# A change to a kernel

A Trainium2 kernel in raw Bass. Each change is traced through the code before it is run; then its result is given, and at the end why.

## The inputs

The reference program's inputs, by name, type and shape:

~~~text
L0_attn_hidden_states: float32 [2, 1024, 512]
L0_attn_Wq: float32 [384, 512]
L0_attn_Wk: float32 [384, 512]
L0_attn_Wv: float32 [384, 512]
L0_attn_Wo: float32 [512, 384]
L0_attn_Wb: float32 [6, 512]
L0_attn_Wa: float32 [6, 512]
L0_attn_Wg: float32 [384, 512]
L0_attn_conv_q: float32 [384, 4]
L0_attn_conv_k: float32 [384, 4]
L0_attn_conv_v: float32 [384, 4]
L0_attn_o_norm_w: float32 [64]
L0_attn_A_log: float32 [6]
L0_attn_dt_bias: float32 [6]
L0_ffn_gate_W_packed: int32 [4096, 256]
L0_ffn_gate_scales: float32 [4096, 16]
L0_ffn_up_W_packed: int32 [4096, 256]
L0_ffn_up_scales: float32 [4096, 16]
L0_ffn_down_W_packed: int32 [512, 2048]
L0_ffn_down_scales: float32 [512, 128]
L1_attn_wq_d: float32 [512, 64]
L1_attn_wkv_d: float32 [512, 64]
L1_attn_wq_u: float32 [64, 256]
L1_attn_wk_u: float32 [64, 256]
L1_attn_wv_u: float32 [64, 512]
L1_attn_wo: float32 [512, 512]
L1_ffn_w_gate: float32 [512, 2048]
L1_ffn_w_up: float32 [512, 2048]
L1_ffn_w_down: float32 [2048, 512]
~~~

## The kernel

This version passes the check below. Parts that the changes do not touch are left out, as marked.

~~~python
from contextlib import ExitStack
import numpy as np
import concourse.bass as bass
from concourse import mybir
F32 = mybir.dt.float32
F32R = mybir.dt.float32r
F16 = mybir.dt.float16
BF16 = mybir.dt.bfloat16
I32 = mybir.dt.int32
ALU = mybir.AluOpType
ACT = mybir.ActivationFunctionType
AX = mybir.AxisListType
P = 128
BATCH, SEQ, DIM = 2, 1024, 512
TOKENS = BATCH * SEQ
TILES = TOKENS // P
KT = DIM // P
TB = 512
# ... lines 19 to 22 left out
    def __init__(self, nc, prefix, give_back=False):
        self.nc, self.prefix, self.stack = nc, prefix, ExitStack()
# ... lines 25 to 33 left out
    def sb(self, name, shape, dt=F32):
        return self.stack.enter_context(self.nc.sbuf_tensor(f"{self.prefix}_{name}", shape, dt))
    def ps(self, name, shape, dt=F32):
        return self.stack.enter_context(self.nc.psum_tensor(f"{self.prefix}_{name}", shape, dt))
    def sem(self, name):
        self.sems.append(self.nc.alloc_semaphore(name=f"{self.prefix}_{name}"))
        return self.sems[-1]
# ... lines 41 to 50 left out
def normalise(nc, prefix, stream, ident, feat_hi, feat_lo, feature_tiles, arrivals=None,
              prefetch=None):
    with Scope(nc, prefix) as s:
# ... lines 54 to 57 left out
        BUFFERS = 4
        normed = s.sb("normed", [P, BUFFERS, DIM])
        turned = [s.ps(f"turned{b}", [P, KT, P]) for b in range(BUFFERS)]
# ... lines 61 to 63 left out
        hi_done, lo_done = s.sem("hi_done"), s.sem("lo_done")
# ... lines 65 to 100 left out
            def low(i, b):
                dve.wait_ge(hi_done, i + 1)
                cols = bass.ts(i, P)
                dve.tensor_tensor(feat_lo[:, :, cols], turned[b][:], feat_hi[:, :, cols].bitcast(F32),
                                  ALU.subtract).then_inc(lo_done, 1)
# ... lines 106 to 142 left out
    words, scale, loaded = staging
    sp.dma_start(words[:], codes[bass.ds(group, 1), :, :].rearrange("g p c -> (g p) c")).then_inc(loaded, 16)
    src = scales[bass.ds(group, 1), :, :]
    rows = bass.AP(tensor=src.tensor, offset=src.offset,
                   ap=[[FP4_COLS, P // 16], [0, 16], [1, FP4_COLS]])
    sp.dma_start(scale[:], rows).then_inc(loaded, 16)
def nvfp4_feed_forward(nc, stream, feat_hi, feat_lo, codes, scales, staging):
    words, scale, loaded = staging
# ... lines 151 to 317 left out
KEY = HEADS0 * HEAD_DIM0
CT = KEY // P
CHUNK = P
CHUNKS = SEQ // CHUNK
# ... lines 322 to 332 left out
def project_conv(nc, feat_hi, feat_lo, w_qkv, conv_w, qkv, prefetch):
    with Scope(nc, "pc") as s:
# ... lines 335 to 339 left out
        rows = [s.sb(f"rows{q}", [P, BATCH, SEQ]) for q in range(3)]
# ... lines 341 to 369 left out
        def _(act):
# ... lines 371 to 379 left out
            def body(tile, first, last):
                for q in range(3):
# ... lines 382 to 385 left out
                    for blk in range(BLOCKS):
                        act.wait_ge(product_done, 4 * n + blk + 13)
                        b, half = divmod(blk, SEQ // TB)
# ... lines 389 to 399 left out
        def _(dve):
# ... lines 401 to 407 left out
            def body(tile, last):
                for q in range(3):
# ... lines 410 to 414 left out
                    row = rows[q][:]
                    for i in range(CONV):
                        at = 3 * CONV * tile + CONV * q + i
                        tap = taps[:, bass.ds(at, 1)]
                        src = padded[:, q, :, i:i + SEQ]
# ... lines 420 to 444 left out
def gates_and_decays(nc, feat_hi, feat_lo, w32, rows, arrived, gate, beta, decay):
    with Scope(nc, "gd") as s:
# ... lines 447 to 490 left out
        def _(dve):
# ... lines 492 to 499 left out
            def weight(i):
                dve.wait_ge(silu_done, i + 1)
                row = gate[:, bass.ds(i, 1), 0:KEY]
# ... lines 503 to 528 left out
            spread = rate[:].rearrange("p (o h) -> p o h", o=1).broadcast_to([P, TILES, HEADS0])
# ... lines 530 to 532 left out
def delta_rule(nc, stream, ident, mask, hidden, qkv, beta, decay, w_out):
    with Scope(nc, "dr", give_back=True) as s:
# ... lines 535 to 574 left out
        turned, sums_done, dlog_done, fm_turned, kk_done, qk_done, t0_turned = (
            s.sem(x) for x in ("turned", "sums_done", "dlog_done", "fm_turned", "kk_done", "qk_done", "t0_turned"))
        y_ps, z_ps, w_ps, u_ps, o_ps, state_ps, o_turned, out_ps = (
# ... lines 578 to 581 left out
        summed, normed, scaled, small, a_done, att_done, tt_done, y_done, t_done = (
# ... lines 583 to 610 left out
        def _(sp):
            sp.dma_start(w32, w_out.rearrange("(k p) n -> p k n", p=P)).then_inc(arrived, 16)
            def load(c):
                for b in range(BATCH):
                    cols = slice(b * SEQ + c * CHUNK, b * SEQ + (c + 1) * CHUNK)
                    sp.dma_start(raw[c % 2][:, b], qkv[:, :, cols].rearrange("i p t -> p i t")).then_inc(raw_in[c % 2], 16)
            load(0)
            for c in range(CHUNKS):
# ... lines 619 to 622 left out
                for b in range(BATCH):
                    sp.wait_ge(gated, 2 * c + b + 1)
                    rows = hidden[(b * CHUNKS + c) * P:(b * CHUNKS + c + 1) * P, :]
# ... lines 626 to 713 left out
        def _(dve):
# ... lines 715 to 733 left out
            def add_output(c):
                dve.wait_ge(residual_in, 32 * c + 32)
                for b in range(BATCH):
                    dve.wait_ge(out_ps, 2 * c + b + 1)
                    row = stream[:, tile_of(b, c), :]
                    bank = banks[6 + b][:].rearrange("p (o n) -> p o n", o=1)
                    dve.tensor_tensor(row, row, bank, ALU.add).then_inc(written, 1)
            def chunk(c, first):
# ... lines 742 to 790 left out
                for b in range(BATCH):
                    dve.wait_ge(u_ps, 2 * c + b + 1)
                    own = slice(HEADS0 * b, HEADS0 * (b + 1))
# ... lines 794 to 818 left out
                for b in range(BATCH):
                    row = o_n[:, b:b + 1, :]
# ... lines 821 to 827 left out
        def _(pe):
# ... lines 829 to 843 left out
            def chunk(c, pair, u, first):
# ... lines 845 to 878 left out
                for kind, done in ((0, kk_done), (1, qk_done)):
                    pe.wait_ge(fm_done, 6 * c + 6)
                    for i in (0, 1, 2, 3, 4, 5, 6, 7, 8, 10, 9, 11):
# ... lines 882 to 888 left out
                        if i in (6, 7, 11):
                            last.then_inc(done, 1)
# ... lines 891 to 971 left out
def delta_attention(nc, stream, ident, mask, arrivals, hidden, w_qkv, conv_w, w_gate, head_rows, w_out):
    with Scope(nc, "da") as keep:
        qkv = nc.dram_tensor("qkv", (3 * CT, P, TOKENS), F32).ap()
        beta, decay = keep.sb("beta", [P, TILES, HEADS0]), keep.sb("decay", [P, TILES, HEADS0])
        with Scope(nc, "daf") as f:
# ... lines 977 to 983 left out
            project_conv(nc, feat_hi, feat_lo, w_qkv, conv_w, qkv, gate_loads)
            gates_and_decays(nc, feat_hi, feat_lo, gate_w, gate_rows, gate_in, stream, beta, decay)
        delta_rule(nc, stream, ident, mask, hidden, qkv, beta, decay, w_out)
HEADS1, HALF, HEAD_DIM1, LATENT = 16, 16, 32, 64
# ... lines 988 to 994 stand in the diff
        wd32 = s.sb("wd32", [P, KT, P])
        wv32 = s.sb("wv32", [P, DIM])
        wd_hi, wd_lo = s.sb("wd_hi", [P, KT, P], F32R), s.sb("wd_lo", [P, KT, P], F32R)
        wv_hi, wv_lo = s.sb("wv_hi", [P, DIM], F32R), s.sb("wv_lo", [P, DIM], F32R)
        lat_ps = [s.ps(f"lat{b}", [P, TB]) for b in range(2)]
        val_ps = [s.ps(f"val{b}", [P, DIM]) for b in range(2)]
        arrived = s.sem("arrived")
# ... lines 1002 to 1013 stand in the diff
            sp.dma_start(wv32[KV, :], w_value).then_inc(arrived, 16)
        @block.scalar
        def _(act):
            act.wait_ge(arrived, 32)
            act.copy(wd_hi[:], wd32[:]).then_inc(w_hi_done, 1)
            act.copy(wv_hi[KV, :], wv32[KV, :]).then_inc(w_hi_done, 1)
            for b in range(BLOCKS):
                act.wait_ge(lat_done, b + 1)
# ... lines 1022 to 1029 stand in the diff
            dve.tensor_tensor(wd_lo[:], wd32[:], wd_hi[:].bitcast(F32), ALU.subtract).then_inc(w_lo_done, 1)
            dve.tensor_tensor(wv_lo[KV, :], wv32[KV, :], wv_hi[KV, :].bitcast(F32),
                              ALU.subtract).then_inc(w_lo_done, 1)
            for b in range(BLOCKS):
                dve.wait_ge(hi_done, b + 1)
# ... lines 1035 to 1044 stand in the diff
            pe.wait_ge(w_lo_done, 2)
            for b in range(BLOCKS):
                if b >= 2:
                    pe.wait_ge(lo_done, b - 1)
                cols = slice(b * TB, (b + 1) * TB)
                for kt in range(KT):
                    last = matmul3(pe, lat_ps[b % 2][:], wd_hi[:, kt, :], wd_lo[:, kt, :],
                                   feat_hi[:, kt, cols], feat_lo[:, kt, cols], kt == 0, kt == KT - 1)
                last.then_inc(lat_done, 1)
            for i in range(TILES):
# ... lines 1055 to 1065 stand in the diff
        tables = s.sb("tables", [P, 2, SEQ])
        part = s.sb("part", [P, 4, SEQ])
        rot = s.sb("rot", [P, 2, SEQ])
        rot_hi, rot_lo = s.sb("rot_hi", [P, 2, SEQ], F32R), s.sb("rot_lo", [P, 2, SEQ], F32R)
        product = [s.ps(f"product{b}", [P, 2, TB]) for b in range(4)]
        arrived, wu_hi_done, wu_lo_done = s.sem("arrived"), s.sem("wu_hi_done"), s.sem("wu_lo_done")
# ... lines 1072 to 1078 stand in the diff
                body(n, n // QUADS, n % QUADS)
        @block.sync
# ... lines 1081 to 1094 stand in the diff
        def _(pe):
            pe.sem_inc(proj_done, 4)
            pe.wait_ge(wu_lo_done, 1)
            def body(n, b, quad):
# ... lines 1099 to 1108 left out
        def _(dve):
            dve.wait_ge(wu_hi_done, 1)
            dve.tensor_tensor(wu_lo[:], wu32[:], wu_hi[:].bitcast(F32), ALU.subtract).then_inc(wu_lo_done, 1)
            dve.sem_inc(part_done, 4)
            def low(n):
                dve.wait_ge(rot_hi_done, n + 1)
                dve.tensor_tensor(rot_lo[:, n % 2, :], rot[:, n % 2, :], rot_hi[:, n % 2, :].bitcast(F32),
                                  ALU.subtract).then_inc(rot_lo_done, 1)
# ... lines 1117 to 1128 left out
        def _(pool):
            def body(n, b, quad):
                pool.wait_ge(part_done, 2 * n + 6)
                pool.wait_ge(stored[quad % 2], 32 * (QUADS // 2 * b + quad // 2) + 32)
                pool.tensor_tensor(rot[:, quad % 2, :], part[:, 2 * (n % 2), :], part[:, 2 * (n % 2) + 1, :], ALU.add).then_inc(rot_done, 1)
            passes(pool, body)
        @block.scalar
        def _(act):
            act.wait_ge(arrived, 32)
            act.copy(wu_hi[:], wu32[:]).then_inc(wu_hi_done, 1)
            def body(n, b, quad):
# ... lines 1140 to 1179 stand in the diff
                body(n, False, False)
# ... lines 1181 to 1356 stand in the diff
                scores = k_scores if prologue and t % 2 else q_scores
                if not prologue:
                    pe.wait_ge(max_done, T * g + t)
                elif T * g + t >= 2:
                    pe.wait_ge(max_done, T * g + t - 1)
                for half in range(2):
                    last = pe.matmul(scores[:, half, :], q_stack[j][:, t * P:(t + 1) * P],
                                     k_stack[j][:, half * TB:(half + 1) * TB], start=True, stop=True)
                last.then_inc(a_done, 1)
# ... lines 1366 to 1376 stand in the diff
                    last = pe.matmul(k_scores[:, half, :], k_stack[j][:, t * P:(t + 1) * P],
                                     q_stack[j][:, half * TB:(half + 1) * TB], start=True, stop=True)
                last.then_inc(b_done, 1)
# ... lines 1380 to 1407 stand in the diff
                    g = QUAD * n + j
                    early = first and j == 0
                    for t in range(T):
                        ahead, tile = divmod(t + AHEAD, T)
                        if t == 5 and not early:
                            if not (last and j == QUAD - 1):
                                pe.wait_ge(top_copied, g + 2)
# ... lines 1415 to 1425 left out
            turn_top(0, 0, True)
            for t in range(AHEAD - T):
                query_scores(1, 0, 1, t, True)
            pe.wait_ge(max_done, AHEAD)
# ... lines 1430 to 1438 stand in the diff
        w_hi, w_lo = s.sb("w_hi", [P, kts, DIM], F32R), s.sb("w_lo", [P, kts, DIM], F32R)
        source = s.sb("source", [P, 2, width])
# ... lines 1441 to 1447 stand in the diff
        block = s.block()
# ... lines 1449 to 1455 stand in the diff
                with pool.Fori(0, QTILES // 2) as pair:
                    for b in range(2):
                        tile = 2 * pair + b
                        pool.wait_ge(turned_done, QTILES * sequence + tile + 1)
                        src = mixed[:, bass.ts(sequence, QUADS), bass.ds(tile, 1), :].rearrange("p q o d -> p (q o) d")
                        pool.tensor_copy(source[:, b, :].rearrange("p (q d) -> p q d", q=QUADS), src)\
                            .then_inc(source_done, 1)
        @block.scalar
        def _(act):
            act.wait_ge(arrived, 16)
            act.copy(w_hi[:], w32[:]).then_inc(w_hi_done, 1)
            with act.Fori(0, TILES // 4) as i:
                for b in range(4):
                    act.wait_ge(turned_done, 4 * i + b + 3)
                    act.wait_ge(out_done, 4 * i + b + 1)
                    act.copy(x_hi[:, b], turned[b][:]).then_inc(hi_done, 1)
        @block.vector
        def _(dve):
            dve.wait_ge(w_hi_done, 1)
            dve.tensor_tensor(w_lo[:], w32[:], w_hi[:].bitcast(F32), ALU.subtract).then_inc(w_lo_done, 1)
            dve.sem_inc(lo_done, 4)
            dve.sem_inc(added, 2)
            def low(i, b):
                dve.wait_ge(hi_done, i + 1)
                dve.tensor_tensor(x_lo[:, b], turned[b][:], x_hi[:, b].bitcast(F32),
                                  ALU.subtract).then_inc(lo_done, 1)
            def add(i, b):
                dve.wait_ge(out_done, i + 5)
                tile = stream[:, bass.ds(i, 1), :]
                dve.tensor_tensor(tile, tile, out_ps[b % 2][:], ALU.add).then_inc(added, 1)
            def body(i, last):
                for pair in range(2):
                    for b in (2 * pair, 2 * pair + 1):
                        if not (last and pair):
                            low(4 * i + b + 2, (b + 2) % 4)
                    for b in (2 * pair, 2 * pair + 1):
# ... lines 1492 to 1498 stand in the diff
        @block.tensor
        def _(pe):
            pe.sem_inc(turned_done, 2)
            pe.sem_inc(out_done, 4)
            pe.wait_ge(w_lo_done, 1)
            def turn(i, b):
                pe.wait_ge(source_done, i + 1)
                pe.wait_ge(lo_done, i + 1)
# ... lines 1507 to 1509 left out
            def product(i, b):
                pe.wait_ge(lo_done, i + 5)
# ... lines 1512 to 1515 left out
                last.then_inc(out_done, 1)
# ... lines 1517 to 1522 left out
                        product(4 * i + b, b)
            for b in range(2):
                turn(b, b)
            with pe.Fori(0, TILES // 4 - 1) as i:
# ... lines 1527 to 1547 stand in the diff
def load_sparse(sp, staged, arrived, weights, group, part):
    sp.dma_start(staged[part % 2][:], weights[group, part]).then_inc(arrived[part], 16)
def sparse_feed_forward(nc, stream, feat_hi, feat_lo, weights, staged, arrived, out):
    with Scope(nc, "sp") as s:
        WIDE = 4 * DIM
# ... lines 1553 to 1572 left out
        def _(sp):
            def load(group, part):
                load_sparse(sp, staged, arrived, weights, group, part)
# ... lines 1576 to 1584 left out
            for tb in range(BLOCKS):
                sp.wait_ge(added, SUB * (BLOCKS * (SPARSE_GROUPS - 1) + tb + 2))
                rows = out[tb * TB:(tb + 1) * TB, :].rearrange("(i p) d -> p i d", p=P)
                sp.dma_start(rows, stream[:, tb * SUB:(tb + 1) * SUB, :]).then_inc(stored, 16)
            sp.wait_ge(stored, 16 * BLOCKS)
        @block.vector
        def _(dve):
# ... lines 1592 to 1594 left out
            def low_weights(g, part):
                dve.wait_ge(w_hi_done, 3 * g + part + 1)
                dve.tensor_tensor(w_lo[part][:], staged[part % 2][:], w_hi[part][:].bitcast(F32),
                                  ALU.subtract).then_inc(w_lo_done, 1)
            def add(n, tb):
                for j in range(SUB):
                    dve.wait_ge(down_done, SUB * (n + 1) + j + 1)
                    tile = stream[:, tb * SUB + j, :]
                    dve.tensor_tensor(tile, tile, down_ps[j][:], ALU.add).then_inc(added, 1)
            def body(g, first, last):
                for tb in range(BLOCKS):
# ... lines 1606 to 1616 left out
                    for a, at in ((0, 0), (1, 3), (2, 5)):
                        count = 3 - a
# ... lines 1619 to 1638 left out
                    dve.tensor_tensor(h_lo[:], hidden[:], h_hi[:].bitcast(F32), ALU.subtract).then_inc(h_lo_done, 1)
# ... lines 1640 to 1680 left out
        def _(pe):
# ... lines 1682 to 1697 left out
            def down(n, g, tb):
# ... lines 1699 to 1701 left out
                for j in range(SUB):
                    pe.wait_ge(added, SUB * n + j + 1)
                    rows = slice(j * P, (j + 1) * P)
# ... lines 1705 to 1720 left out
def four_sublayers(nc, hidden, ident_in, masks_in, w_qkv, conv_w, w_gate, head_rows, w_out0, codes, scales,
                   w_down1, w_value1, w_up1, cos_sin, w_out1, w_sparse, out):
    with Scope(nc, "k") as s:
        stream = s.sb("stream", [P, TILES, DIM])
        ident = s.sb("ident", [P, P])
        arrived = [s.sem(f"arrived{q}") for q in range(BLOCKS)]
        constants_in = s.sem("constants_in")
        with Scope(nc, "l0") as l0:
            mask = l0.sb("mask", [P, N_MASKS, P])
            with nc.Block() as block:
                @block.sync
                def _(sp):
                    for q in range(BLOCKS):
                        rows = hidden[q * TB:(q + 1) * TB, :].rearrange("(i p) d -> p i d", p=P)
# ... lines 1735 to 1755 left out
def rotary_tables():
    inverse = (1.0 / 10000.0 ** (np.arange(0, HALF, 2, dtype=np.float32) / HALF)).astype(np.float32)
# ... lines 1758 to 1773 left out
def nvfp4_layout(x):
    def rows(a):
# ... lines 1776 to 1787 left out
        at = slice(side * LATENT, (side + 1) * LATENT)
        for which, cols in enumerate((w, w[..., swapped])):
# ... lines 1790 to 1820 left out
~~~

## The check

Each version is built for the chip and then run in the instruction-level simulator with its race detector on. The run must end, and the outputs must be finite and agree with the reference within bounds. A version can fail by a data race, a semaphore race, a deadlock, NaN or inf, wrong values, a read of memory that it has not written, or a refusal by the build. The simulator fills memory that was never written with NaN and refuses most reads of bytes that still belong to an earlier tile.

## Change 1, to the kernel above

~~~diff
--- before.py
+++ after.py
@@ -988,7 +988,6 @@
 QUAD = 4
 QUADS = HEADS1 // QUAD
 QTILES = SEQ // P
-PARKED = 4 * SEQ // DIM
 STACK = 4 * HALF
 def latents(nc, feat_hi, feat_lo, w_down, w_value, lat_hi, lat_lo, values):
     with Scope(nc, "lat") as s:
@@ -1002,12 +1001,12 @@
         w_hi_done, w_lo_done = s.sem("w_hi_done"), s.sem("w_lo_done")
         lat_done, val_done = s.sem("lat_done"), s.sem("val_done")
         hi_done, lo_done = s.sem("hi_done"), s.sem("lo_done")
-        val_hi_done, val_lo_done = s.sem("val_hi_done"), s.sem("val_lo_done")
+        val_copied = s.sem("val_copied")
         block = s.block()
         KV = slice(LATENT, 2 * LATENT)
-        def values_of(i, half):
+        def values_of(i):
             b, tile = divmod(i, QTILES)
-            return values[:, QUADS * b:QUADS * (b + 1), tile, :, half * HEAD_DIM1:(half + 1) * HEAD_DIM1]
+            return values[:, QUADS * b:QUADS * (b + 1), tile, :, :]
         @block.sync
         def _(sp):
             sp.dma_start(wd32[:], w_down.rearrange("(k p) n -> p k n", p=P)).then_inc(arrived, 16)
@@ -1022,8 +1021,8 @@
                 act.copy(lat_hi[:, b * TB:(b + 1) * TB], lat_ps[b % 2][:]).then_inc(hi_done, 1)
             for i in range(TILES):
                 act.wait_ge(val_done, i + 1)
-                act.copy(values_of(i, 0), val_ps[i % 2][:].rearrange("p (q h d) -> p q h d", q=QUADS, h=QUAD))\
-                   .then_inc(val_hi_done, 1)
+                act.copy(values_of(i), val_ps[i % 2][:].rearrange("p (q h d) -> p q h d", q=QUADS, h=QUAD))\
+                   .then_inc(val_copied, 1)
         @block.vector
         def _(dve):
             dve.wait_ge(w_hi_done, 2)
@@ -1035,10 +1034,6 @@
                 cols = slice(b * TB, (b + 1) * TB)
                 dve.tensor_tensor(lat_lo[:, cols], lat_ps[b % 2][:], lat_hi[:, cols].bitcast(F32),
                                   ALU.subtract).then_inc(lo_done, 1)
-            for i in range(TILES):
-                dve.wait_ge(val_hi_done, i + 1)
-                dve.tensor_tensor(values_of(i, 1), val_ps[i % 2][:].rearrange("p (q h d) -> p q h d", q=QUADS, h=QUAD),
-                                  values_of(i, 0).bitcast(F32), ALU.subtract).then_inc(val_lo_done, 1)
         @block.tensor
         def _(pe):
             pe.wait_ge(w_hi_done, 2)
@@ -1055,11 +1050,11 @@
                 if i % SUB == 0:
                     pe.wait_ge(lo_done, i // SUB + 1)
                 if i >= 2:
-                    pe.wait_ge(val_lo_done, i - 1)
+                    pe.wait_ge(val_copied, i - 1)
                 cols = slice(i * P, (i + 1) * P)
                 matmul3(pe, val_ps[i % 2][:], lat_hi[KV, cols], lat_lo[KV, cols], wv_hi[KV, :], wv_lo[KV, :],
                         True, True).then_inc(val_done, 1)
-def rotated_heads(nc, lat_hi, lat_lo, w_up, cos_sin, rotated, parked_space, parked):
+def rotated_heads(nc, lat_hi, lat_lo, w_up, cos_sin, rotated):
     with Scope(nc, "rot") as s:
         wu32 = s.sb("wu32", [P, QUADS, 2 * P])
         wu_hi, wu_lo = s.sb("wu_hi", [P, QUADS, 2 * P], F32R), s.sb("wu_lo", [P, QUADS, 2 * P], F32R)
@@ -1072,7 +1067,6 @@
         proj_done, part_done, rot_done = s.sem("proj_done"), s.sem("part_done"), s.sem("rot_done")
         rot_hi_done, rot_lo_done = s.sem("rot_hi_done"), s.sem("rot_lo_done")
         stored = [s.sem(f"stored{x}") for x in range(2)]
-        parked_done = s.sem("parked_done")
         block = s.block()
         def passes(engine, body):
             for n in range(BATCH * QUADS):
@@ -1081,14 +1075,12 @@
         def _(sp):
             sp.dma_start(wu32[:], w_up.rearrange("q p n -> p q n")).then_inc(arrived, 16)
             sp.dma_start(tables[:], cos_sin).then_inc(arrived, 16)
-            sp.dma_start(parked, parked_space).then_inc(parked_done, 16)
             for x in range(2):
                 sp.sem_inc(stored[x], 32)
             for n in range(BATCH * QUADS):
                 for which, half, done in ((0, rot_hi, rot_hi_done), (1, rot_lo, rot_lo_done)):
                     sp.wait_ge(done, n + 1)
                     sp.dma_start(rotated[n, which], half[:, n % 2, :].bitcast(F32)).then_inc(stored[n % 2], 16)
-            sp.wait_ge(parked_done, 16)
             for x in range(2):
                 sp.wait_ge(stored[x], 32 * BATCH * QUADS // 2 + 32)
         @block.tensor
@@ -1140,40 +1132,48 @@
                 act.wait_ge(rot_done, n + 1)
                 act.copy(rot_hi[:, quad % 2, :], rot[:, quad % 2, :]).then_inc(rot_hi_done, 1)
             passes(act, body)
-OUT_ROWS = 2 * HEAD_DIM1 + 1
-OUT_COLS = OUT_ROWS + 1
-LOW_POOL = 768
+SPLIT = 768
+PROBS = QTILES
+OUT_ROWS = 2 * HEAD_DIM1 + 2
+OUT_COLS = HEAD_DIM1 + 1
 AHEAD = QTILES + 4
 BEHIND = 3
-def softmax_heads(nc, ident, values, rotated, parked_space, mixed):
+def softmax_heads(nc, ident, values, rotated, mixed):
     with Scope(nc, "att") as s:
         q_stack = [s.sb(f"q_stack{j}", [P, SEQ], F32R) for j in range(QUAD)]
         k_stack = [s.sb(f"k_stack{j}", [P, SEQ], F32R) for j in range(QUAD)]
         top = [s.sb(f"top{b}", [P, STACK + QTILES]) for b in range(2)]
-        top_rows = s.sb("top_rows", [P, P])
-        head_values = s.sb("head_values", [P, 2, QTILES, P], F32R)
-        probs = parked_space.rearrange("p i d -> p (i d)").rearrange("p (t n) -> p t n", t=4)
-        p_hi, p_lo = s.sb("p_hi", [P, 4, SEQ], F32R), s.sb("p_lo", [P, 4, SEQ], F32R)
-        out_t = s.sb("out_t", [P, 2, TB])
+        top_rows = s.sb("top_rows", [P, P], F32R)
+        split_values = s.sb("split_values", [P, 2, QTILES, P], F32R)
+        whole_values = s.sb("whole_values", [P, 2, QTILES, P])
+        probs = s.sb("probs", [P, PROBS, SEQ])
+        p_hi, p_lo = s.sb("p_hi", [P, 4, SPLIT], F32R), s.sb("p_lo", [P, 4, SPLIT], F32R)
+        out_t = s.sb("out_t", [P, SEQ])
+        fold = s.sb("fold", [P, OUT_COLS])
         inverse = s.sb("inverse", [P, QTILES])
-        parts = s.sb("parts", [P, 2, QTILES, HEAD_DIM1])
         q_scores, k_scores = s.ps("q_scores", [P, 2, TB]), s.ps("k_scores", [P, 2, TB])
-        out_ps = [s.ps(f"out{b}", [P, TB]) for b in range(2)]
-        turned = s.ps("turned", [P, 2, TB])
+        out_first, out_rest = s.ps("out_first", [P, TB]), s.ps("out_rest", [P, 2, TB])
+        turned = s.ps("turned", [P, TB])
         loaded = [s.sem(f"loaded{j}") for j in range(QUAD)]
         ones_done = s.sem("ones_done")
-        a_done, max_done, top_turned, top_done = (s.sem(x) for x in ("a_done", "max_done", "top_turned", "top_done"))
-        b_done, exp_done, hi_done, lo_dve, lo_pool = (s.sem(x) for x in ("b_done", "exp_done", "hi_done", "lo_dve", "lo_pool"))
-        top_copied = s.sem("top_copied")
-        values_ready, out_done, copied_act, copied_dve = (s.sem(x) for x in ("values_ready", "out_done", "copied_act", "copied_dve"))
-        out_turned, inverse_done, parts_done, mixed_done = (s.sem(x) for x in ("out_turned", "inverse_done", "parts_done", "mixed_done"))
+        a_done, max_done, top_turned, top_copied, top_done = (
+            s.sem(x) for x in ("a_done", "max_done", "top_turned", "top_copied", "top_done"))
+        b_done, exp_done, hi_done, lo_done = (s.sem(x) for x in ("b_done", "exp_done", "hi_done", "lo_done"))
+        v_hi_done, v_lo_done, v_whole_done = (s.sem(x) for x in ("v_hi_done", "v_lo_done", "v_whole_done"))
+        out_done, copied_act, copied_dve = (s.sem(x) for x in ("out_done", "copied_act", "copied_dve"))
+        out_turned, inverse_done, mixed_done = (s.sem(x) for x in ("out_turned", "inverse_done", "mixed_done"))
         block = s.block()
         PASSES = BATCH * QUADS
+        HEADS = QUAD * PASSES
         TURN = 4
-        SPREADS = ((0, 3), (3, 6), (6, 8))
         T = QTILES
         TOP = slice(STACK, STACK + T)
-        ZEROS = slice(P - P // 4, P - P // 4 + T)
+        TOP_ROW = slice(STACK, STACK + 1)
+        ZERO_ROW = slice(P - P // 4, P - P // 4 + 1)
+        REST = TB // 2
+        ONES_MADE = 11 + 3 * QUAD
+        def values_of(n, j):
+            return values[:, bass.ds(n, 1), :, j, :].rearrange("p o t d -> p (o t) d")
         def passes(engine, body):
             body(0, True, False)
             with engine.Fori(1, PASSES - 1) as n:
@@ -1181,176 +1181,167 @@
             body(PASSES - 1, False, True)
         @block.sync
         def _(sp):
-            sp.wait_ge(ones_done, 5 + 3 * QUAD)
-            for n in range(PASSES):
-                for j in range(QUAD):
-                    if n:
-                        sp.wait_ge(b_done, T * (QUAD * (n - 1) + j + 1))
-                    for first, dst, which, copies in ((0, q_stack[j], 0, 0), (0, q_stack[j], 1, 0),
-                                                      (LATENT, k_stack[j], 0, P * SEQ), (LATENT, k_stack[j], 1, P * SEQ)):
-                        at = rotated[n, 0 if copies else which, first + HALF * j:first + HALF * (j + 1), :]
-                        src = bass.AP(tensor=at.tensor, offset=at.offset, ap=[[copies, 2], [SEQ, HALF], [1, SEQ]])
-                        rows = slice(which * STACK // 2, (which + 1) * STACK // 2)
-                        sp.dma_start(dst[rows, :].bitcast(F32), src).then_inc(loaded[j], 16)
-                    sp.dma_start(q_stack[j][TOP, :].bitcast(F32), k_stack[j][ZEROS, :].bitcast(F32)).then_inc(loaded[j], 16)
+            sp.wait_ge(ones_done, ONES_MADE)
+            def load(n, j):
+                for first, dst, which, copies in ((0, q_stack[j], 0, 0), (0, q_stack[j], 1, 0),
+                                                  (LATENT, k_stack[j], 0, P * SEQ), (LATENT, k_stack[j], 1, P * SEQ)):
+                    at = rotated[n, 0 if copies else which, first + HALF * j:first + HALF * (j + 1), :]
+                    src = bass.AP(tensor=at.tensor, offset=at.offset, ap=[[copies, 2], [SEQ, HALF], [1, SEQ]])
+                    rows = slice(which * STACK // 2, (which + 1) * STACK // 2)
+                    sp.dma_start(dst[rows, :].bitcast(F32), src).then_inc(loaded[j], 16)
+                sp.dma_start(q_stack[j][TOP_ROW, :].bitcast(F32), k_stack[j][ZERO_ROW, :].bitcast(F32))\
+                  .then_inc(loaded[j], 16)
+            def place_top(g):
+                sp.wait_ge(top_copied, g + 1)
+                row = q_stack[g % QUAD][TOP_ROW, :].rearrange("r (t q) -> r t q", t=T)
+                sp.dma_start(row.bitcast(F32), top_rows[TOP, :].bitcast(F32)).then_inc(top_done, 16)
+            for j in range(QUAD):
+                load(0, j)
+            place_top(0)
+            for g in range(HEADS):
+                if g + 1 < HEADS:
+                    place_top(g + 1)
+                if g + QUAD < HEADS:
+                    sp.wait_ge(b_done, T * (g + 1))
+                    load(g // QUAD + 1, g % QUAD)
         @block.gpsimd
         def _(pool):
-            def low(n, j, t):
-                at = T * (QUAD * n + j) + t
+            def low(at, slot, buffer):
                 pool.wait_ge(hi_done, at + 1)
-                pool.tensor_tensor(p_lo[:, t % 4, 0:LOW_POOL], probs[:, t % 4, 0:LOW_POOL],
-                                   p_hi[:, t % 4, 0:LOW_POOL].bitcast(F32), ALU.subtract).then_inc(lo_pool, 1)
-            def add_parts(n, j):
-                g = QUAD * n + j
-                pool.wait_ge(parts_done, 2 * g + 2)
-                dst = mixed[:, bass.ds(n, 1), :, HEAD_DIM1 * j:HEAD_DIM1 * (j + 1)].rearrange("p o t d -> p (o t) d")
-                pool.tensor_tensor(dst, parts[:, 0], parts[:, 1], ALU.add).then_inc(mixed_done, 1)
+                pool.tensor_tensor(p_lo[:, buffer, :], probs[:, slot, 0:SPLIT],
+                                   p_hi[:, buffer, :].bitcast(F32), ALU.subtract).then_inc(lo_done, 1)
+            def low_values(g, n, j):
+                pool.wait_ge(v_hi_done, g + 1)
+                pool.tensor_tensor(split_values[:, j % 2, :, HEAD_DIM1:2 * HEAD_DIM1], values_of(n, j),
+                                   split_values[:, j % 2, :, 0:HEAD_DIM1].bitcast(F32),
+                                   ALU.subtract).then_inc(v_lo_done, 1)
+            pool.wait_ge(ones_done, ONES_MADE)
+            low_values(0, 0, 0)
             def body(n, first, last):
                 for j in range(QUAD):
+                    g = QUAD * n + j
                     for t in range(T):
-                        low(n, j, t)
-                        if t == 4 and not (first and j < 2):
-                            add_parts(n + (j - 2) // QUAD, (j - 2) % QUAD)
+                        low(T * g + t, t, t % 4)
+                        if t == 5 and not (last and j == QUAD - 1):
+                            low_values(g + 1, n + (j + 1) // QUAD, (j + 1) % QUAD)
             passes(pool, body)
-            for j in (QUAD - 2, QUAD - 1):
-                add_parts(PASSES - 1, j)
         @block.scalar
         def _(act):
             act.preload_act_table(ACT.Exp)
+            def high_values(g, n, j, first):
+                if not first:
+                    act.wait_ge(out_done, T * (g - 1))
+                act.copy(split_values[:, j % 2, :, 0:HEAD_DIM1], values_of(n, j)).then_inc(v_hi_done, 1)
             def copy_out(g, first):
                 act.wait_ge(out_done, T * (g + 1))
                 if not first:
                     act.wait_ge(out_turned, g)
-                act.copy(out_t[0:OUT_COLS, 0, :], out_ps[0][0:OUT_COLS, :]).then_inc(copied_act, 1)
-            def high(at, t, first):
+                act.copy(out_t[:, 0:TB], out_first[:]).then_inc(copied_act, 1)
+            def high(at, slot, buffer, first):
                 act.wait_ge(exp_done, at + 1)
                 if not first:
                     act.wait_ge(out_done, at - 3)
-                act.copy(p_hi[:, t % 4, :], probs[:, t % 4, :]).then_inc(hi_done, 1)
+                act.copy(p_hi[:, buffer, :], probs[:, slot, 0:SPLIT]).then_inc(hi_done, 1)
             def body(n, first, last):
                 for j in range(QUAD):
                     g = QUAD * n + j
+                    early = first and j == 0
                     for t in range(T):
                         at = T * g + t
-                        early = first and j == 0
                         act.wait_ge(b_done, at + 1)
-                        if not (early and t < 4):
-                            act.wait_ge(lo_dve, at - 3)
-                            act.wait_ge(lo_pool, at - 3)
-                        act.activation(probs[:, t % 4, :], k_scores[:], ACT.Exp).then_inc(exp_done, 1)
+                        if not (early and t < PROBS):
+                            act.wait_ge(out_done, at - PROBS + 1)
+                        act.activation(probs[:, t, :], k_scores[:], ACT.Exp).then_inc(exp_done, 1)
                         if t == BEHIND and not early:
                             copy_out(g - 1, first and j == 1)
                         if not (early and t == 0):
-                            high(at - 1, (t - 1) % T, early and t < 5)
+                            high(at - 1, (t - 1) % T, (t - 1) % 4, early and t < 5)
+                        if t == BEHIND + 1 and not (last and j == QUAD - 1):
+                            high_values(g + 1, n + (j + 1) // QUAD, (j + 1) % QUAD, early)
+            act.wait_ge(ones_done, ONES_MADE)
+            high_values(0, 0, 0, True)
             passes(act, body)
-            high(T * QUAD * PASSES - 1, T - 1, False)
-            copy_out(QUAD * PASSES - 1, False)
+            high(T * HEADS - 1, T - 1, (T - 1) % 4, False)
+            copy_out(HEADS - 1, False)
         @block.vector
         def _(dve):
             ones = probs[:, 0, :]
             dve.memset(ones, 1.0).then_inc(ones_done, 1)
             for b in range(2):
                 dve.memset(top[b][:], 0.0).then_inc(ones_done, 1)
-            by_query = turned[:, :, 0:T // 2 * OUT_COLS].rearrange("p a (t d) -> p a t d", d=OUT_COLS)
-            by_tile = "p (a t) d -> p a t d"
-            dve.wait_ge(ones_done, 3)
-            for buffer in range(2):
-                dve.memset(head_values[:, buffer].bitcast(F32), 0.0).then_inc(ones_done, 1)
+            dve.memset(fold[:], 0.0).then_inc(ones_done, 1)
+            dve.memset(split_values[:].bitcast(F32), 0.0).then_inc(ones_done, 1)
+            dve.memset(whole_values[:], 0.0).then_inc(ones_done, 1)
             for j in range(QUAD):
                 dve.memset(q_stack[j][P // 2:, :].bitcast(F32), 0.0).then_inc(ones_done, 1)
                 dve.memset(k_stack[j][P // 2:, :].bitcast(F32), 0.0).then_inc(ones_done, 1)
-            dve.wait_ge(ones_done, 5 + 2 * QUAD)
+            dve.wait_ge(ones_done, 6 + 2 * QUAD)
             for j in range(QUAD):
-                dve.tensor_copy(k_stack[j][TOP, :], ones[TOP, :]).then_inc(ones_done, 1)
-            extra = head_values[:, :, :, 2 * HEAD_DIM1:OUT_COLS].rearrange("p b t x -> p (b t) x")
-            dve.tensor_copy(extra, ones[:, 0:4 * T].rearrange("p (t x) -> p t x", x=2)).then_inc(ones_done, 1)
-            def values_of(n, j, buffer):
-                dve.tensor_copy(head_values[:, buffer, :, 0:2 * HEAD_DIM1],
-                                 values[:, bass.ds(n, 1), :, j, :].rearrange("p o t d -> p (o t) d"))\
-                    .then_inc(values_ready, 1)
+                dve.tensor_copy(k_stack[j][TOP_ROW, :], ones[TOP_ROW, :]).then_inc(ones_done, 1)
+            for target in (split_values, whole_values):
+                sums = target[:, :, :, 2 * HEAD_DIM1:OUT_ROWS].rearrange("p b t x -> p (b t) x")
+                dve.tensor_copy(sums, ones[:, 0:4 * T].rearrange("p (t x) -> p t x", x=2)).then_inc(ones_done, 1)
+            for half in range(2):
+                rows = slice(half * HEAD_DIM1, (half + 1) * HEAD_DIM1)
+                dve.tensor_copy(fold[rows, 0:HEAD_DIM1], ident[rows, rows]).then_inc(ones_done, 1)
+            dve.tensor_copy(fold[TOP_ROW, HEAD_DIM1:OUT_COLS], ones[TOP_ROW, 0:1]).then_inc(ones_done, 1)
+            def whole(g, n, j, first):
+                if not first:
+                    dve.wait_ge(out_done, T * (g - 1))
+                dve.tensor_copy(whole_values[:, j % 2, :, 0:HEAD_DIM1], values_of(n, j)).then_inc(v_whole_done, 1)
             def maximum(g, buffer, t, first, scores=q_scores):
                 if t == 0 and not first:
                     dve.wait_ge(top_turned, g - 1)
                 dve.wait_ge(a_done, T * g + t + 1)
                 dve.tensor_reduce(top[buffer][:, STACK + t:STACK + t + 1], scores[:], AX.XY, ALU.max,
                                   negate=True).then_inc(max_done, 1)
-            def copy_top(g):
+            def copy_top(g, first):
                 dve.wait_ge(top_turned, g + 1)
-                if not (isinstance(g, int) and g == 0):
-                    dve.wait_ge(top_done, len(SPREADS) * g)
-                dve.tensor_copy(top_rows[TOP, :], turned[TOP, 0, 0:P]).then_inc(top_copied, 1)
-            def spread_top(g, j, piece):
-                dve.wait_ge(top_copied, g + 1)
-                tiles = slice(*SPREADS[piece])
-                count = tiles.stop - tiles.start
-                source = top_rows[TOP, :].unsqueeze(1).broadcast_to([T, count, P])
-                own = ident[TOP, STACK + tiles.start:STACK + tiles.stop].unsqueeze(2).broadcast_to([T, count, P])
-                dve.tensor_tensor(q_stack[j][TOP, :].rearrange("r (t q) -> r t q", t=T)[:, tiles, :], source, own,
-                                  ALU.mult).then_inc(top_done, 1)
-            def low(at, t):
-                dve.wait_ge(hi_done, at + 1)
-                dve.tensor_tensor(p_lo[:, t % 4, LOW_POOL:], probs[:, t % 4, LOW_POOL:],
-                                  p_hi[:, t % 4, LOW_POOL:].bitcast(F32), ALU.subtract).then_inc(lo_dve, 1)
+                if not first:
+                    dve.wait_ge(top_done, 16 * g)
+                dve.tensor_copy(top_rows[TOP, :], turned[TOP, 0:P]).then_inc(top_copied, 1)
             def copy_out(g, first):
                 dve.wait_ge(out_done, T * (g + 1))
                 if not first:
                     dve.wait_ge(out_turned, g)
-                dve.tensor_copy(out_t[0:OUT_COLS, 1, :], out_ps[1][0:OUT_COLS, :]).then_inc(copied_dve, 1)
-            def invert_sums(g, first):
+                dve.tensor_copy(out_t[:, TB:].rearrange("p (a q) -> p a q", a=2), out_rest[:, :, 0:REST])\
+                   .then_inc(copied_dve, 1)
+            by_query = turned[:, 0:T * OUT_COLS].rearrange("p (t d) -> p t d", d=OUT_COLS)
+            def normalise_head(g, n, j):
                 dve.wait_ge(out_turned, g + 1)
-                if not first:
-                    dve.wait_ge(parts_done, 2 * g)
-                dve.reciprocal(inverse[:].rearrange("p (a t) -> p a t", a=2), by_query[:, :, :, OUT_ROWS - 1])\
-                   .then_inc(inverse_done, 1)
-            def normalise_part(g, x, first):
+                dve.reciprocal(inverse[:], by_query[:, :, HEAD_DIM1]).then_inc(inverse_done, 1)
                 dve.wait_ge(inverse_done, g + 1)
-                if not first:
-                    dve.wait_ge(mixed_done, g)
-                spread = inverse[:].unsqueeze(2).broadcast_to([P, T, HEAD_DIM1]).rearrange(by_tile, a=2)
-                dve.tensor_tensor(parts[:, x].rearrange(by_tile, a=2),
-                                  by_query[:, :, :, HEAD_DIM1 * x:HEAD_DIM1 * (x + 1)], spread,
-                                  ALU.mult).then_inc(parts_done, 1)
+                dst = mixed[:, bass.ds(n, 1), :, HEAD_DIM1 * j:HEAD_DIM1 * (j + 1)].rearrange("p o t d -> p (o t) d")
+                dve.tensor_tensor(dst, by_query[:, :, 0:HEAD_DIM1],
+                                  inverse[:].unsqueeze(2).broadcast_to([P, T, HEAD_DIM1]), ALU.mult).then_inc(mixed_done, 1)
             def body(n, first, last):
                 for j in range(QUAD):
                     g = QUAD * n + j
                     early = first and j == 0
                     for t in range(T):
-                        if not (early and t < 2):
-                            low(T * g + t - 2, (t - 2) % T)
                         ahead, tile = divmod(t + AHEAD, T)
-                        if t == 0:
-                            values_of(n, j, j % 2)
-                        if t == 1 and not (first and j < 2):
-                            invert_sums(g - 2, first and j == 2)
-                            normalise_part(g - 2, 0, first and j == 2)
-                        if t == 2 and not (first and j < 2):
-                            normalise_part(g - 2, 1, first and j == 2)
                         if t == BEHIND and not early:
                             copy_out(g - 1, first and j == 1)
-                        if t > TURN and not (last and j == QUAD - 1):
-                            spread_top(g + 1, (j + 1) % QUAD, t - TURN - 1)
                         if not (last and j + ahead >= QUAD):
                             maximum(g + ahead, (j + ahead) % 2, tile, first and j + ahead < 2)
                         if t == TURN and not (last and j == QUAD - 1):
-                            copy_top(g + 1)
+                            copy_top(g + 1, False)
+                        if t == BEHIND + 2 and not (last and j == QUAD - 1):
+                            whole(g + 1, n + (j + 1) // QUAD, (j + 1) % QUAD, early)
+                        if t == T - 2 and not early:
+                            normalise_head(g - 1, n - (j == 0), (j - 1) % QUAD)
+            whole(0, 0, 0, True)
             for t in range(T):
                 maximum(0, 0, t, True, (q_scores, k_scores)[t % 2])
-            copy_top(0)
-            for piece in range(len(SPREADS)):
-                spread_top(0, 0, piece)
+            copy_top(0, True)
             for t in range(AHEAD - T):
                 maximum(1, 1, t, True, (q_scores, k_scores)[t % 2])
             passes(dve, body)
-            for t in (T - 2, T - 1):
-                low(T * (QUAD * PASSES - 1) + t, t)
-            copy_out(QUAD * PASSES - 1, False)
-            for g in (QUAD * PASSES - 2, QUAD * PASSES - 1):
-                invert_sums(g, False)
-                for x in range(2):
-                    normalise_part(g, x, False)
+            copy_out(HEADS - 1, False)
+            normalise_head(HEADS - 1, PASSES - 1, QUAD - 1)
         @block.tensor
         def _(pe):
-            pe.wait_ge(ones_done, 5 + 3 * QUAD + 1)
+            pe.wait_ge(ones_done, ONES_MADE)
             def query_scores(g, n, j, t, prologue=False):
                 if t == 0:
                     pe.wait_ge(loaded[j], 80 * (n + 1))
@@ -1366,11 +1357,11 @@
             def turn_top(g, buffer, first):
                 pe.wait_ge(max_done, T * (g + 1))
                 if not first:
-                    pe.wait_ge(parts_done, 2 * (g - 2))
-                pe.transpose(turned[0:STACK + T, 0, 0:P], top[buffer][:], ident[:]).then_inc(top_turned, 1)
+                    pe.wait_ge(mixed_done, g - 1)
+                pe.transpose(turned[0:STACK + T, 0:P], top[buffer][:], ident[:]).then_inc(top_turned, 1)
             def key_scores(g, j, t, first):
                 if t == 0:
-                    pe.wait_ge(top_done, len(SPREADS) * (g + 1))
+                    pe.wait_ge(top_done, 16 * g + 16)
                 if not (first and t == 0):
                     pe.wait_ge(exp_done, T * g + t)
                 for half in range(2):
@@ -1380,28 +1371,28 @@
             def output(g, buffer, t, first):
                 at = T * g + t
                 if t == 0:
-                    pe.wait_ge(values_ready, g + 1)
+                    pe.wait_ge(v_lo_done, g + 1)
+                    pe.wait_ge(v_whole_done, g + 1)
                     if not first:
                         pe.wait_ge(copied_act, g)
                         pe.wait_ge(copied_dve, g)
                 pe.wait_ge(hi_done, at + 1)
-                pe.wait_ge(lo_dve, at + 1)
-                pe.wait_ge(lo_pool, at + 1)
-                for which, part in enumerate((p_hi, p_lo)):
-                    for half in range(2):
-                        last = pe.matmul(out_ps[half][:], head_values[:, buffer, t, :],
-                                         part[:, t % 4, half * TB:(half + 1) * TB],
-                                         start=(t == 0 and which == 0), stop=(t == T - 1 and which == 1))
-                last.then_inc(out_done, 1)
+                for part, done in ((p_hi, None), (p_lo, lo_done)):
+                    if done:
+                        pe.wait_ge(done, at + 1)
+                    start, stop = t == 0 and part is p_hi, t == T - 1 and part is p_lo
+                    pe.matmul(out_first[:], split_values[:, buffer, t, :], part[:, t % 4, 0:TB], start=start, stop=stop)
+                    pe.matmul(out_rest[:, 0, 0:REST], split_values[:, buffer, t, :], part[:, t % 4, TB:], start=start, stop=stop)
+                pe.matmul(out_rest[:, 1, 0:REST], whole_values[:, buffer, t, :], probs[:, t, SPLIT:],
+                          start=t == 0, stop=t == T - 1).then_inc(out_done, 1)
             def turn_out(g, first):
                 if not first:
-                    pe.wait_ge(parts_done, 2 * g)
+                    pe.wait_ge(mixed_done, g)
                 pe.wait_ge(copied_act, g + 1)
                 pe.wait_ge(copied_dve, g + 1)
                 for t in range(T):
-                    half, at = divmod(t, T // 2)
-                    last = pe.transpose(turned[:, half, at * OUT_COLS:(at + 1) * OUT_COLS],
-                                        out_t[0:OUT_COLS, half, at * P:(at + 1) * P], ident[0:OUT_COLS, 0:OUT_COLS])
+                    last = pe.matmul(turned[:, t * OUT_COLS:(t + 1) * OUT_COLS], out_t[:, t * P:(t + 1) * P], fold[:],
+                                     start=True, stop=True)
                 last.then_inc(out_turned, 1)
             def body(n, first, last):
                 for j in range(QUAD):
@@ -1430,9 +1421,9 @@
             key_scores(0, 0, 0, True)
             passes(pe, body)
             for t in range(T - BEHIND, T):
-                output(QUAD * PASSES - 1, 1, t, False)
-            turn_out(QUAD * PASSES - 1, False)
-def project_out(nc, prefix, stream, ident, mixed, w_out, width, parked_space, parked):
+                output(HEADS - 1, 1, t, False)
+            turn_out(HEADS - 1, False)
+def project_out(nc, prefix, stream, ident, mixed, w_out, width):
     kts = width // P
     with Scope(nc, prefix) as s:
         w32 = s.sb("w32", [P, kts, DIM])
@@ -1441,7 +1432,6 @@
         x_hi, x_lo = s.sb("x_hi", [P, 4, kts, P], F32R), s.sb("x_lo", [P, 4, kts, P], F32R)
         turned = [s.ps(f"turned{b}", [P, kts, P]) for b in range(4)]
         out_ps = [s.ps(f"out{b}", [P, DIM]) for b in range(2)]
-        restored = s.sem("restored")
         arrived, w_hi_done, w_lo_done = s.sem("arrived"), s.sem("w_hi_done"), s.sem("w_lo_done")
         source_done, turned_done = s.sem("source_done"), s.sem("turned_done")
         hi_done, lo_done, out_done, added = (s.sem(x) for x in ("hi_done", "lo_done", "out_done", "added"))
@@ -1449,7 +1439,6 @@
         @block.sync
         def _(sp):
             sp.dma_start(w32[:], w_out.rearrange("(k p) n -> p k n", p=P)).then_inc(arrived, 16)
-            sp.dma_start(parked_space, parked).then_inc(restored, 16)
         @block.gpsimd
         def _(pool):
             with pool.Fori(0, BATCH) as sequence:
@@ -1492,7 +1481,6 @@
                         add(4 * i + b, b)
             for b in range(2):
                 low(b, b)
-            dve.wait_ge(restored, 16)
             with dve.Fori(0, TILES // 4 - 1) as i:
                 body(i, False)
             body(TILES // 4 - 1, True)
@@ -1527,21 +1515,19 @@
                 body(i, False)
             body(TILES // 4 - 1, True)
 def latent_attention(nc, stream, ident, w_down, w_value, w_up, cos_sin, w_out):
-    parked = nc.dram_tensor("parked", (P, PARKED, DIM), F32).ap()
-    parked_space = stream[:, 0:PARKED, :]
     rotated = nc.dram_tensor("rotated", (BATCH * QUADS, 2, P, SEQ), F32).ap()
     with Scope(nc, "la") as keep:
-        values = keep.sb("values", [P, BATCH * QUADS, QTILES, QUAD, 2 * HEAD_DIM1], F32R)
+        values = keep.sb("values", [P, BATCH * QUADS, QTILES, QUAD, HEAD_DIM1])
         with Scope(nc, "lal") as l:
             lat_hi, lat_lo = l.sb("lat_hi", [P, TOKENS], F32R), l.sb("lat_lo", [P, TOKENS], F32R)
             with Scope(nc, "laf") as f:
                 feat_hi, feat_lo = f.sb("feat_hi", [P, KT, TOKENS], F32R), f.sb("feat_lo", [P, KT, TOKENS], F32R)
                 normalise(nc, "n1a", stream, ident, feat_hi, feat_lo, feature_tiles_plain)
                 latents(nc, feat_hi, feat_lo, w_down, w_value, lat_hi, lat_lo, values)
-            rotated_heads(nc, lat_hi, lat_lo, w_up, cos_sin, rotated, parked_space, parked)
+            rotated_heads(nc, lat_hi, lat_lo, w_up, cos_sin, rotated)
         mixed = keep.sb("mixed", [P, BATCH * QUADS, QTILES, QUAD * HEAD_DIM1])
-        softmax_heads(nc, ident, values, rotated, parked_space, mixed)
-        project_out(nc, "po1", stream, ident, mixed, w_out, DIM, parked_space, parked)
+        softmax_heads(nc, ident, values, rotated, mixed)
+        project_out(nc, "po1", stream, ident, mixed, w_out, DIM)
 SPARSE_HIDDEN = 2048
 SPARSE_GROUP = 4 * P
 SPARSE_GROUPS = SPARSE_HIDDEN // SPARSE_GROUP
~~~

### Trace

**Step 1. Inventory.**
- `PARKED` is removed. `latents` drops the DVE loop and `val_lo_done`, and `val_copied` is new. `values` becomes F32 with a last dim of 32.
- `rotated_heads` and `project_out` lose the parking DMAs of `stream` with `parked_done` and `restored`.
- `softmax_heads`: `probs` gets its own 8 slots, `p_hi/p_lo` get 768 columns, and `split_values`, `whole_values` and `fold` are new. `top_rows` is F32R, `out_t` is [P, 1024], and `parts` is gone. PSUM now has `out_first`, `out_rest` and a one-bank `turned`.
- sync: `place_top` by DMA into `TOP_ROW`, and `load` reordered.
- gpsimd: `low`, `low_values`. scalar: `high_values`, `high`. vector: `whole`, `copy_top`, `normalise_head`.
- tensor: new waits in `turn_top`, `key_scores`, `output` and `turn_out`, plus a `fold` matmul.

**Step 2. `latents`.** Can PE overwrite `val_ps[i % 2]` before it is read? Its only reader is now the ACT copy. `pe.wait_ge(val_copied, i - 1)` at i = 2 needs copy 0, and at i = 15 it needs copy 13. The bank is free, and the destination [P, 4, 4, 32] matches.

**Step 3. Parking.** `stream` is no longer borrowed for `probs`, so the store, the restore and their waits guard nothing. `add` reads the untouched stream.

**Step 4. Space.** Bytes per partition:
- `stream`, `values`, `mixed`, the eight stacks and `probs`: 5 × 32768 = 163840.
- `split_values` and `whole_values`: 16384.
- `p_hi` and `p_lo`: 24576.
- `out_t`: 4096.
- `ident` 512, `top` 576, `top_rows` 512, `fold` 132, `inverse` 32.

The total is 210660, against about 212992 usable. The old set was 210944 + 1632 = 212576, so the new one is smaller and anything unseen still fits. PSUM takes 2+2+1+2+1 = 8 banks. `turned` uses 8 × 33 = 264 of its 512 columns.

**Step 5. Constants.** Does `ONES_MADE = 11 + 3 * QUAD` = 23 match? The memsets are 1 + 2 + 1 + 1 + 1 + 8 = 14, which equals `6 + 2 * QUAD`. The copies are 4 + 2 + 2 + 1 = 9. The sum is 23.

**Step 6. Operands.** `top_rows[TOP, :]` is 8 × 128 and the target row is [1, 8, 128], tile-major on both sides. The destination stays in partition 64 through dim 0. ACT, DVE and Pool write the F32R halves, and `whole_values` × `probs` is F32 on both sides. `out_rest[:, 0, 0:256]` and `[:, 1, 0:256]` each lie in one bank. `fold` adds rows 0–31 to rows 32–63 and takes row 64 as the sum, with all other rows zero. Pool touches SBUF only.

**Step 7. `place_top`.** Could two DMAs on `top_done` fill each other's count? `copy_top(g)` waits `top_done` ≥ 16g before it raises `top_copied`, and SP issues placement g after that. Only one is in flight, so 16g + 16 means it has landed. Placement g+1 precedes SP's `sp.wait_ge(b_done, T * (g + 1))`, so key scores of g+1 do not depend on that later wait. `load` of head g+4 starts after the last key-score read of g.

**Step 8. Buffers of probabilities.** `exp` at tile `at` waits `out_done` ≥ at − 7, so the previous user of the slot (at − 8) is finished. `high` waits at − 3 for four buffers. `low` follows `hi_done`. `high_values(g+1)` waits `out_done` ≥ T·g, so head g−1 has released the same parity. `low_values` inherits that through `v_hi_done`, and `whole` has the same wait.

**Step 9. The `turned` bank.** It holds the transposed maxima and then the turned-out head. `turn_top(g)` now has `pe.wait_ge(mixed_done, g - 1)`; before it was `parts_done, 2 * (g - 2)`, which is g − 2 heads at two increments each. Which heads are normalised by then?

`normalise_head(k)` increments `mixed_done` once, so k heads completed means value k. DVE calls `normalise_head(g - 1, ...)` in head g at `t == T - 2`, t = 6. In the same head at `t == TURN`, t = 4, it calls `copy_top(g + 1, False)`, which begins `dve.wait_ge(top_turned, g + 2)`. The t = 4 call stands first in DVE's in-order queue.

Head 0: `copy_top(1)` needs `top_turned` ≥ 2, from `turn_top(1)`. Its wait would be `mixed_done` ≥ 0, which passes.

Head 1: at t = 4 DVE waits `top_turned` ≥ 3. The third increment comes from `turn_top(2)`, which needs `mixed_done` ≥ 1. That value comes only from `normalise_head(0)`, at t = 6 of head 1, behind the waiting `copy_top(2)`. `mixed_done` is still 0.

**Step 10. Can `first` or PE order open the cycle?** The body's call of `turn_top` is left out. Its head number is fixed by `top_turned` counting one per head and by `T * (g + 1)`. If `first` were true for head 2, a middle trip still decides it. Take n = 1, j = 0, g = 4: DVE at t = 4 waits `top_turned` ≥ 6, `turn_top(5)` waits `mixed_done` ≥ 4, and heads 0 to 3 are then needed. Head 3 is normalised at t = 6 of g = 4. `mixed_done` stands at 3. Inside the `Fori`, `first` is expected to be False. The cycle uses only DVE order plus this PE wait, so the place of the call in PE's body does not matter. The printed `pe.wait_ge(top_copied, g + 2)` at t = 5 adds another PE block on the same chain. No other printed increment of `mixed_done` exists, since Pool's `add_parts` is removed.

**Step 11. Remaining places.** `turn_out(g)` waits `mixed_done` ≥ g, meaning heads 0 to g−1, normalised in the preceding DVE head. That value is reachable. `output` at t = 0 waits copies g, made at t = 3 of ACT's and DVE's head g; unseen PE lines place it there or later through `BEHIND`.

**Step 12. Weighing.** Space, constants, operands and buffer reuse all close. The wait in `turn_top` asks for one head more than DVE can have normalised: `copy_top(g+1)` → `turn_top(g+1)` → `normalise_head(g-1)` → behind `copy_top(g+1)`. This holds on every schedule, from head 1 on or at the latest in the loop. The forecast is a deadlock. The remaining doubt is the left-out call in PE's body.

Verdict before the run: it deadlocks (chance of passing: 4 in 100).

### Result

The version deadlocked.

~~~text
DeadlockException: Deadlock detected!
simulate(): machine quiescent with 35 timeline(s) still parked — deadlock:
  core 0 I-10686: parked on SemWait { wait: SyncWait { sync_type: semaphore, id: 205, ant_name: Some("att_mixed_done"), wait_mode: sem_ge_imm, wait_value: Some(2), wait_reg: None }, receive_overhead_ns: 29 }
  core 0 I-8499: parked on SemWait { wait: SyncWait { sync_type: semaphore, id: 191, ant_name: Some("att_top_copied"), wait_mode: sem_ge_imm, wait_value: Some(4), wait_reg: None }, receive_overhead_ns: 0 }
  core 0 I-8762: parked on SemWait { wait: SyncWait { sync_type: semaphore, id: 195, ant_name: Some("att_hi_done"), wait_mode: sem_ge_imm, wait_value: Some(21), wait_reg: None }, receive_overhead_ns: 35 }
[cut]
~~~

## Trying a fix

Steps 9 and 10 found the cycle. `att_mixed_done` ≥ 2 is PE's `turn_top(3)`, so `turn_top(2)` likely ran as `first`. `att_top_copied` ≥ 4 is SP's `place_top(3)`, behind DVE's `copy_top(3)`; `att_hi_done` ≥ 21 is Pool's `low` at tile 20, downstream. Head 1 is normalised at t = 6.

~~~diff
--- before.py
+++ after.py
@@ -1358,5 +1358,5 @@
                 pe.wait_ge(max_done, T * (g + 1))
                 if not first:
-                    pe.wait_ge(mixed_done, g - 1)
+                    pe.wait_ge(mixed_done, g - 2)
                 pe.transpose(turned[0:STACK + T, 0:P], top[buffer][:], ident[:]).then_inc(top_turned, 1)
             def key_scores(g, j, t, first):
~~~

`turn_top(3)` now needs only head 0, normalised in DVE's head 1. In general `turn_top(g)` needs heads 0 to g-3, the last ones turned into the bank if `turn_out(g-2)` likely follows it behind the t = 5 wait on `top_copied`. A different left-out order could show a race or wrong values. Space and counts do not change; later waits and values, hidden so far, are the remaining risk. Chance of passing: 88 in 100.

The patched version passed the check.

The run confirms that asking for one head fewer breaks the cycle and that no second fault stood behind it; the patched version was not run on a chip. The patch cures the fault and gives up no part of the change. `turn_out(g)` needs no mending: in DVE's queue the increments for heads 0 to g-1 stand before any wait on `turn_out(g)`. The place of `turn_out` in PE's body and the `first` of `turn_top(2)` were guesses at left-out lines.

## Why change 1 failed

The rule comes from the code's waits and queue order: a wait for a shared bank may ask only for readers whose increments do not stand, in their own queue, behind a wait that depends, directly or through other queues, on the instruction being held. The earlier kernel kept to it with `parts_done, 2 * (g - 2)`, two increments for each of g-2 heads. A chip would hang too: the Trainium skill's page "Debugging Trainium Hangs" names unsatisfiable semaphore waits as a cause.

The trace in hindsight. The forecast of a deadlock was right. Step 9 decided it, setting `turn_top` against DVE's `copy_top` before `normalise_head`; step 10 generalised it to later heads.

Step 9 misplaces the stall. It says that the third increment comes from `turn_top(2)`, "which needs `mixed_done` ≥ 1". Its order of `normalise_head(0)` behind `copy_top(2)` holds, but the parked value is 2, so `turn_top(2)` got through, likely called with `first` true in a left-out call. The first stall is `turn_top(3)` in head 2. Step 10 allowed for this, and its numbers for g = 4 hold.

The result settles the doubt about the left-out PE call: its place did not save the version.

To carry over. When a wait for a shared PSUM bank is rewritten for a new consumer, count which head the consumer has finished at that point of its own in-order queue, and check that the increment awaited does not stand behind a wait that depends, directly or through other engines, on the producer being held.
